# A change to a kernel

A Trainium2 kernel in raw Bass. Each change is traced through the code before it is run; then its result is given, and at the end why.

## The inputs

From the reference program:

~~~python
kernel_name = 'mk_cond_seq_d1_seqx_r4_3995c1'
~~~

The reference program's inputs, by name, type and shape:

~~~text
x: float32 [8, 512, 256]
cond_2048: float32 [8, 512]
mask_BxS_ff1: float32 [8, 512]
L0_cond_norm_w: float32 [256]
L0_cond_norm_b: float32 [256]
L0_cond_q_w: float32 [256, 256]
L0_cond_q_b: float32 [256]
L0_cond_k_w: float32 [256, 256]
L0_cond_k_b: float32 [256]
L0_cond_v_w: float32 [256, 256]
L0_cond_v_b: float32 [256]
L0_cond_emb_w: float32 [512, 512]
L0_cond_emb_b: float32 [512]
L0_cond_sb_norm_w: float32 [256]
L0_cond_sb_norm_b: float32 [256]
L0_cond_out_w: float32 [256, 256]
L0_cond_out_b: float32 [256]
~~~

## The kernel

This version passes the check below. Parts that the changes do not touch are left out, as marked.

~~~python
from contextlib import ExitStack
import concourse.bass as bass
from concourse import mybir
F32 = mybir.dt.float32
BF16 = mybir.dt.bfloat16
ALU = mybir.AluOpType
ACT = mybir.ActivationFunctionType
AXIS_X = mybir.AxisListType.X
P = 128
B, T, D = 8, 512, 256
HEADS = 16
HD = D // HEADS
TE = 512
EPS = 1e-5
MASKED = 1000000.0
CH = T // P
KD = D // P
KE = TE // P
GH = 4
NG = HEADS // GH
GC = GH * HD
STEPS = NG * CH
UNITS = STEPS * GH
MAX_LEAD = 7
P_SLOTS = 4
ST_BANKS = 2
MX_BANKS = 3
JOB_BANKS = 2
PARTS = 3
ROWS_PROD = 6 * HD
ROWS_MASK = ROWS_PROD + PARTS
ROWS_ALL = ROWS_MASK + 2
VW = 32
TWO_ONES = 1.0 + 0x3F80 / 2 ** 23
MID, END = range(2)
JOBS = [
# ... lines 37 to 42 left out
def jobs_at(step, place):
    return [n for n, j in enumerate(JOBS) if j[:2] == (step, place)]
def bank_of(unit, banks):
    return unit % banks if unit < UNITS - 1 else 1
def bank_before(unit, banks):
    return next(v for v in range(unit - 1, unit - UNITS, -1) if bank_of(v % UNITS, banks) == bank_of(unit, banks))
def exists(batch):
    return not isinstance(batch, int) or 0 <= batch < B
def job_exists(kind, i, db, b):
    if kind == "cturn" and i == NG:
        return exists(b + 1)
    return exists(b + db)
def wait(engine, semaphore, count):
    if not isinstance(count, int) or count > 0:
        engine.wait_ge(semaphore, count)
def wait_apart(engine, met, semaphore, count):
    if not isinstance(count, int):
        engine.wait_ge(met, 1)
    wait(engine, semaphore, count)
def attention_layer(nc, x, cond, mask, norm_w, norm_b, q_w, q_b, k_w, k_b, v_w, v_b,
                    emb_w, emb_b, sb_w, sb_b, out_w, out_b, out):
    with ExitStack() as ctx:
        def sb(name, shape, dt=F32):
            return ctx.enter_context(nc.sbuf_tensor(name, shape, dt))
        def psum(name, shape, dt=F32):
            return ctx.enter_context(nc.psum_tensor(name, shape, dt))
        def sem(name):
            return ctx.enter_context(nc.semaphore(name))
        w_qk = sb("w_qk", [P, KD, NG, 2 * GC])
        w_v = sb("w_v", [P, KD, D])
        w_o = sb("w_o", [P, KD, D])
        w_e = sb("w_e", [P, KE, 2 * D])
        nw_col = sb("nw_col", [P, KD])
        nb_col = sb("nb_col", [P, KD])
        nb_wide = sb("nb_wide", [P, KD, P])
        sbw_col = sb("sbw_col", [P, KD])
        sbb_col = sb("sbb_col", [P, KD])
        eb_col = sb("eb_col", [P, 2 * KD])
        qkb_col = sb("qkb_col", [P, NG])
        vb_row = sb("vb_row", [P, D])
        ob_row = sb("ob_row", [P, D])
        ident = sb("ident", [P, P])
        exponent = sb("exponent", [P, CH])
        cond_in = sb("cond_in", [B, TE])
        cond_tanh = sb("cond_tanh", [B, TE])
        cond_silu = sb("cond_silu", [B, TE])
        cond_t = sb("cond_t", [P, KE, B])
        emb_t = sb("emb_t", [P, 2 * KD, B])
        mod_a = sb("mod_a", [P, 2, KD, B])
        mod_b = sb("mod_b", [P, 2, KD, B])
        mod_now = sb("mod_now", [P, 4, KD])
        mask_in = sb("mask_in", [B, T])
        mask_bias = sb("mask_bias", [B, T])
        mask_rest = sb("mask_rest", [B, 2, T])
        mask_parts = sb("mask_parts", [B, PARTS, T], BF16)
        mask_col = sb("mask_col", [P, CH, B])
# ... lines 99 to 107 left out
        x_norm_t = sb("x_norm_t", [P, KD, T])
# ... lines 109 to 111 left out
        q_rows = sb("q_rows", [P, NG, GH, T], BF16)
        k_rows = sb("k_rows", [P, NG, GH, T], BF16)
# ... lines 114 to 128 left out
        h_tanh = sb("h_tanh", [P, KD, T])
        h_lin = sb("h_lin", [P, KD, T])
# ... lines 131 to 133 left out
        st_ps = [psum(f"st_ps{i}", [P, T]) for i in range(ST_BANKS)]
        mx_ps = [psum(f"mx_ps{i}", [P, T]) for i in range(MX_BANKS)]
        pv_ps = psum("pv_ps", [P, T])
        job_ps = [psum(f"job_ps{i}", [P, T]) for i in range(JOB_BANKS)]
        qk_dram = nc.dram_tensor("qk_dram", (NG, PARTS, HD, 2 * GH, T), BF16, kind="Internal").ap()
        mask_dram = nc.dram_tensor("mask_dram", (B, PARTS, T), BF16, kind="Internal").ap()
        x_loaded = sem("x_loaded")
        res_loaded = sem("res_loaded")
        cond_loaded = sem("cond_loaded")
        mask_loaded = sem("mask_loaded")
        weights_loaded = sem("weights_loaded")
        mask_saved = sem("mask_saved")
        parts_saved = [sem(f"parts_saved{i}") for i in range(PARTS)]
        rows_filled = [sem(f"rows_filled{i}") for i in range(NG)]
        max_filled = [sem(f"max_filled{i}") for i in range(NG)]
        out_saved = sem("out_saved")
        consts_ready = sem("consts_ready")
        q_preset = sem("q_preset")
        k_preset = sem("k_preset")
        wide_ready = sem("wide_ready")
        tanh_ready = sem("tanh_ready")
        bias_summed = sem("bias_summed")
        mask_turned = sem("mask_turned")
        silu_ready = sem("silu_ready")
        cond_turned = sem("cond_turned")
        cond_ready = sem("cond_ready")
        emb_ready = sem("emb_ready")
        emb_loaded = sem("emb_loaded")
        scaled = sem("scaled")
        maskp_ready = sem("maskp_ready")
        setup_chain = sem("setup_chain")
        pool_chain = sem("pool_chain")
        split_chain = sem("split_chain")
        setup_done = sem("setup_done")
# ... lines 168 to 178 left out
        xt_ready = sem("xt_ready")
# ... lines 180 to 188 left out
        x_norm_ready = sem("x_norm_ready")
# ... lines 190 to 193 left out
        mod_ready = sem("mod_ready")
# ... lines 195 to 200 left out
        def batch_of(view, batch):
            return view[bass.ds(batch, 1)].rearrange("a p c f -> (a p) c f")
        def emptied(kind, i, batch):
            if kind == "proj":
                return part0_ready, NG * batch + i + 1
            if kind == "yturn":
                return y_ready, NG * batch + i + 1
            if kind == "cturn":
                return max_split, NG * batch + i + 1
            of = {"xturn": xt_ready, "vproj": v_plain_ready, "hturn": h_lin_ready, "outp": out_ready}[kind]
            return of, 2 * batch + i + 1
# ... lines 212 to 220 left out
        def run(engine, body, stop=B - 1):
            for b in (-1, 0, 1):
                body(b)
            with engine.Fori(2, stop) as b:
                body(b)
            for b in range(stop, B + 1):
                body(b)
        block = ctx.enter_context(nc.Block())
        @block.tensor
        def _(pe):
            pe.wait_ge(weights_loaded, WEIGHT_DMAS * 16)
            pe.wait_ge(wide_ready, 1)
            for g in range(NG):
                for k in range(KD):
                    pe.matmul(st_ps[0][:, g:g + 1], w_qk[:, k, g, :], nb_col[:, k:k + 1],
                              start=(k == 0), stop=(k == KD - 1))
            for k in range(KD):
                mm = pe.matmul(st_ps[1][:, 0:D], nb_wide[:, k, :], w_v[:, k, :], start=(k == 0), stop=(k == KD - 1))
            mm.then_inc(bias_summed, 1)
            pe.wait_ge(scaled, 1)
            def embedding():
                pe.wait_ge(mask_loaded, 16)
                for c in range(CH):
                    mm = pe.transpose(mx_ps[1][:, c * B:(c + 1) * B], mask_in[:, c * P:(c + 1) * P], ident[0:B, 0:B])
                mm.then_inc(mask_turned, 1)
                pe.wait_ge(silu_ready, 1)
                for k in range(KE):
                    mm = pe.transpose(st_ps[1][:, k * B:(k + 1) * B], cond_silu[:, k * P:(k + 1) * P],
                                      ident[0:B, 0:B])
                mm.then_inc(cond_turned, 1)
                pe.wait_ge(cond_ready, 1)
                pe.wait_ge(emb_loaded, EMB_DMAS * 16)
                for m in range(2 * KD):
                    for k in range(KE):
                        mm = pe.matmul(mx_ps[0][:, m * B:(m + 1) * B], w_e[:, k, m * P:(m + 1) * P], cond_t[:, k, :],
                                       start=(k == 0), stop=(k == KE - 1))
                mm.then_inc(emb_ready, 1)
                pe.wait_ge(setup_done, 1)
            def max_unit(b, t, h):
                ahead = t + MAX_LEAD
                mb, step = (b, ahead) if ahead < STEPS else (b + 1, ahead - STEPS)
                if not exists(mb):
                    return
                g, c = step // CH, step % CH
                if c == 0 and h == 0:
                    pe.wait_ge(rows_filled[g], ROW_DMAS * 16 * (mb + 1))
                u = GH * step + h
                wait(pe, max_done, UNITS * mb + bank_before(u, MX_BANKS) + 1)
                pe.matmul(mx_ps[bank_of(u, MX_BANKS)][:, :], q_rows[0:ROWS_MASK, g, h, c * P:(c + 1) * P],
                          k_rows[0:ROWS_MASK, g, h, :], start=True, stop=True).then_inc(max_ready, 1)
            def st_unit(b, t, h):
                if not exists(b):
                    return
                g, c = t // CH, t % CH
                if c == 0 and h == 0:
                    pe.wait_ge(max_filled[g], 2 * 16 * (b + 1))
                u = GH * t + h
                wait(pe, exp_done, UNITS * b + bank_before(u, ST_BANKS) + 1)
                pe.matmul(st_ps[bank_of(u, ST_BANKS)][:, :], k_rows[0:ROWS_ALL, g, h, c * P:(c + 1) * P],
                          q_rows[0:ROWS_ALL, g, h, :], start=True, stop=True).then_inc(st_ready, 1)
            def pv_step(b, t):
                b, t = (b, t - 1) if t else (b - 1, STEPS - 1)
# ... lines 283 to 289 left out
                for h in range(GH):
                    mm = pe.matmul(pv_ps[VW * h:VW * (h + 1), :], v_rows[:, c, g * GH + h, :], probs[:, t % P_SLOTS, h, :],
                                   start=(c == 0), stop=(c == CH - 1), tile_position=(0, VW * h), skip_group_check=True)
                mm.then_inc(pv_done, 1)
            def job(at, b):
                _, _, kind, i, db = JOBS[at]
                if not job_exists(kind, i, db, b):
                    return
                ps, d = job_ps[at % JOB_BANKS], b + db
                freed = bank_freed(at, b)
                if freed:
                    wait(pe, *freed)
                if kind == "proj":
                    pe.wait_ge(xt_ready, KD * (d + 1))
                    for k in range(KD):
                        mm = pe.matmul(ps[:, :], w_qk[:, k, i, :], x_norm_t[:, k, :], start=(k == 0), stop=(k == KD - 1))
                elif kind == "vproj":
                    pe.wait_ge(xt_ready, KD * (d + 1))
                    for c in range(2):
                        tok = (2 * i + c) * P
                        for k in range(KD):
                            mm = pe.matmul(ps[:, c * D:(c + 1) * D], x_norm_t[:, k, tok:tok + P], w_v[:, k, :],
                                           start=(k == 0), stop=(k == KD - 1))
                elif kind == "xturn":
                    pe.wait_ge(x_norm_ready, CH * (d + 1))
                    for c in range(CH):
                        mm = pe.transpose(ps[:, c * P:(c + 1) * P], x_norm[:, c, i * P:(i + 1) * P], ident[:, :])
                elif kind == "cturn":
                    pe.wait_ge(max_done, GH * CH * (NG * d + i + 1))
                    mm = pe.transpose(ps[0:GH * CH, 0:P], negmax[:, i % 2, :], ident[:, :])
                elif kind == "yturn":
                    pe.wait_ge(yt_ready, NG * d + i + 1)
                    for c in range(CH):
                        mm = pe.transpose(ps[:, c * P:(c + 1) * P], y_t[:, c * P:(c + 1) * P], ident[:, :])
                elif kind == "hturn":
                    pe.wait_ge(y_norm_ready, CH * (d + 1))
                    for c in range(CH):
                        mm = pe.transpose(ps[:, c * P:(c + 1) * P], y_norm[:, c, i * P:(i + 1) * P], ident[:, :])
                else:
                    pe.wait_ge(h_ready, KD * (d + 1))
                    for c in range(2):
                        tok = (2 * i + c) * P
                        for k in range(KD):
                            mm = pe.matmul(ps[:, c * D:(c + 1) * D], h_t[:, k, tok:tok + P], w_o[:, k, :],
                                           start=(k == 0), stop=(k == KD - 1))
                mm.then_inc(turned[kind], 1)
            def body(b):
                for t in range(STEPS):
# ... lines 338 to 343 left out
                        st_unit(b, t, h)
                    for n in jobs_at(t, END):
                        job(n, b)
                    if t == 6 and isinstance(b, int) and b == -1:
                        embedding()
            run(pe, body)
        @block.scalar
        def _(act):
            act.wait_ge(cond_loaded, 16)
            act.activation(cond_tanh[:, :], cond_in[:, :], ACT.Tanh, scale=0.5).then_inc(tanh_ready, 1)
            act.wait_ge(scaled, 1)
            def exp_unit(b, t, h):
                if not exists(b):
                    return
                u = GH * t + h
                if h == 0:
                    wait(act, pv_done, STEPS * b + t - P_SLOTS + 1)
                act.wait_ge(st_ready, UNITS * b + u + 1)
                act.activation(probs[:, t % P_SLOTS, h, :], st_ps[bank_of(u, ST_BANKS)][:, :], ACT.Exp).then_inc(exp_done, 1)
            def read_job(at, b, half):
                _, _, kind, i, db = JOBS[at]
# ... lines 365 to 367 left out
                if kind == "proj" and half == 1:
                    wait(act, parts_saved[0], 16 * (NG * d + i))
                    act.activation(qk_parts[:, 0, :], ps[:, :], ACT.Identity,
                                   bias=qkb_col[:, i:i + 1]).then_inc(part0_ready, 1)
                elif kind == "hturn" and half == 1:
                    act.activation(h_lin[:, i, :], ps[:, :], ACT.Identity, bias=mod_now[:, 2, i:i + 1],
                                   scale=mod_now[:, 0, i:i + 1]).then_inc(h_lin_ready, 1)
                elif half == 1:
                    return
                elif kind == "proj":
                    act.wait_ge(turned["proj"], NG * d + i + 1)
                    wait(act, rest_ready, NG * d + i)
                    act.activation(qk_full[:, :], ps[:, :], ACT.Identity, bias=qkb_col[:, i:i + 1])
                elif kind == "xturn":
                    act.wait_ge(turned["xturn"], KD * d + i + 1)
                    wait(act, turned["proj"], NG * d)
                    act.copy(x_norm_t[:, i, :], ps[:, :]).then_inc(xt_ready, 1)
                elif kind == "vproj":
                    act.wait_ge(turned["vproj"], 2 * d + i + 1)
                    wait(act, v_biased_ready, NG * d)
                    act.copy(v_plain[:, 2 * i:2 * i + 2, :], ps[:, :].rearrange("p (c f) -> p c f", f=D)
                             ).then_inc(v_plain_ready, 1)
                elif kind == "hturn":
                    act.wait_ge(turned["hturn"], KD * d + i + 1)
                    act.wait_ge(mod_ready, d + 1)
                    wait(act, h_ready, KD * d)
                    act.activation(h_tanh[:, i, :], ps[:, :], ACT.Tanh, bias=mod_now[:, 3, i:i + 1],
                                   scale=mod_now[:, 1, i:i + 1])
                elif kind == "cturn":
                    g = i % NG
                    act.wait_ge(max_split, NG * d + i + 1)
                    for part in range(2):
                        act.dma_start(
# ... lines 401 to 403 left out
            def yt_copy(b, t):
                n = t // CH - 1
                b, g = (b, n) if n >= 0 else (b - 1, NG - 1)
                if not exists(b):
                    return
                act.wait_ge(pv_done, STEPS * b + CH * (g + 1))
                wait(act, turned["yturn"], NG * b + g)
                act.copy(y_t[:, :], pv_ps[:, :]).then_inc(yt_ready, 1)
            def body(b):
                for t in range(STEPS):
# ... lines 414 to 428 left out
            run(act, body)
        @block.vector
        def _(dve):
            dve.memset(k_rows[ROWS_PROD:P, :, :, :].bitcast(F32), TWO_ONES).then_inc(k_preset, 1)
            def scale_weights():
                dve.wait_ge(weights_loaded, WEIGHT_DMAS * 16)
                dve.wait_ge(bias_summed, 1)
                dve.tensor_tensor(qkb_col[:, :], qkb_col[:, :], st_ps[0][:, 0:NG], ALU.add)
                dve.tensor_tensor(vb_row[:, :], vb_row[:, :], st_ps[1][:, 0:D], ALU.add)
                for k in range(KD):
                    dve.tensor_scalar(w_qk[:, k, :, :], w_qk[:, k, :, :], nw_col[:, k:k + 1], None, ALU.mult)
                    dve.tensor_scalar(w_v[:, k, :], w_v[:, k, :], nw_col[:, k:k + 1], None, ALU.mult)
                dve.tensor_scalar(w_o[:, :, :], w_o[:, :, :], 0.5, None, ALU.mult).then_inc(scaled, 1)
            def mask_rows():
                dve.wait_ge(mask_loaded, 16)
                dve.tensor_scalar(mask_bias[:, :], mask_in[:, :], -1.0, MASKED, ALU.add, ALU.mult).then_inc(setup_chain, 1)
                dve.wait_ge(setup_chain, 1)
                dve.tensor_copy(mask_parts[:, 0, :], mask_bias[:, :]).then_inc(setup_chain, 1)
                dve.wait_ge(setup_chain, 2)
                dve.tensor_tensor(mask_rest[:, 0, :], mask_bias[:, :], mask_parts[:, 0, :], ALU.subtract).then_inc(setup_chain, 1)
                dve.wait_ge(setup_chain, 3)
                dve.tensor_copy(mask_parts[:, 1, :], mask_rest[:, 0, :]).then_inc(setup_chain, 1)
                dve.wait_ge(setup_chain, 4)
                dve.tensor_tensor(mask_rest[:, 1, :], mask_rest[:, 0, :], mask_parts[:, 1, :], ALU.subtract).then_inc(setup_chain, 1)
                dve.wait_ge(setup_chain, 5)
                dve.tensor_copy(mask_parts[:, 2, :], mask_rest[:, 1, :]).then_inc(maskp_ready, 1)
                dve.wait_ge(tanh_ready, 1)
                dve.scalar_tensor_tensor(cond_tanh[:, :], cond_tanh[:, :], 1.0, cond_in[:, :], ALU.add, ALU.mult
                                         ).then_inc(setup_chain, 1)
                dve.wait_ge(setup_chain, 6)
                dve.tensor_scalar(cond_silu[:, :], cond_tanh[:, :], 0.5, None, ALU.mult).then_inc(silu_ready, 1)
            def embedding():
                dve.wait_ge(mask_turned, 1)
                dve.tensor_copy(mask_col[:, :, :], mx_ps[1][:, 0:CH * B].rearrange("p (c b) -> p c b", b=B))
                dve.wait_ge(cond_turned, 1)
                dve.tensor_copy(cond_t[:, :, :], st_ps[1][:, 0:KE * B].rearrange("p (k b) -> p k b", b=B)).then_inc(cond_ready, 1)
                dve.wait_ge(emb_ready, 1)
                for m in range(2 * KD):
                    dve.tensor_scalar(emb_t[:, m, :], mx_ps[0][:, m * B:(m + 1) * B], eb_col[:, m:m + 1],
                                      1.0 if m < KD else 0.0, ALU.add, ALU.add).then_inc(setup_chain, 1)
                dve.wait_ge(setup_chain, 6 + 2 * KD)
                for k in range(KD):
                    dve.tensor_scalar(mod_a[:, 0, k, :], emb_t[:, k, :], sbw_col[:, k:k + 1], None, ALU.mult)
                    dve.scalar_tensor_tensor(mod_b[:, 0, k, :], emb_t[:, k, :], sbb_col[:, k:k + 1], emb_t[:, KD + k, :],
                                             ALU.mult, ALU.add).then_inc(setup_chain, 1)
                dve.wait_ge(setup_chain, 6 + 3 * KD)
                dve.tensor_scalar(mod_a[:, 1, :, :], mod_a[:, 0, :, :], 0.5, None, ALU.mult)
                dve.tensor_scalar(mod_b[:, 1, :, :], mod_b[:, 0, :, :], 0.5, None, ALU.mult).then_inc(setup_done, 1)
            def max_unit(b, t, h):
                ahead = t + MAX_LEAD
                mb, step = (b, ahead) if ahead < STEPS else (b + 1, ahead - STEPS)
                if not exists(mb):
                    return
                g, c = step // CH, step % CH
                if c == 0 and h == 0:
                    wait(dve, turned["cturn"], NG * mb + g - 1)
                dve.wait_ge(max_ready, UNITS * mb + GH * step + h + 1)
                dve.tensor_reduce(negmax[:, g % 2, h * CH + c:h * CH + c + 1], mx_ps[bank_of(GH * step + h, MX_BANKS)][:, :],
                                  AXIS_X, ALU.max, negate=True).then_inc(max_done, 1)
            def stats(src, raw, c):
                dve.bn_stats(raw[:, c, :], src[:, c, :]).then_inc(bn_ready, 1)
            def moments(raw, mv, negmean, vareps, ready, nth):
                dve.wait_ge(bn_ready, 2 * CH * nth + CH)
                dve.memset(spacer[:, :], 0.0)
                for c in range(CH):
                    dve.bn_aggr(mv[:, c, :], raw[:, c, :]).then_inc(bn_ready, 1)
                dve.wait_ge(bn_ready, 2 * CH * (nth + 1))
                dve.tensor_scalar(negmean[:, :], mv[:, :, 0], -1.0, None, ALU.mult)
                dve.tensor_scalar(vareps[:, :], mv[:, :, 1], EPS, None, ALU.add).then_inc(ready, 1)
# ... lines 498 to 557 left out
            def y_stat(b, t, h):
                if not exists(b - 1):
                    return
                if t == 3:
                    if h == 0:
                        dve.wait_ge(y_ready, NG * b)
                        wait(dve, y_norm_ready, CH * (b - 1))
                    stats(y, y_stats, h)
                elif h == 0:
                    moments(y_stats, y_mv, y_negmean, y_vareps, y_stat_ready, nth_stats(b, 1))
            def body(b):
                for t in range(STEPS):
# ... lines 570 to 587 left out
                        if t in (3, 4):
                            y_stat(b, t, h)
                    if t == 1 and isinstance(b, int) and b == -1:
                        scale_weights()
                        mask_rows()
                    if t == 6 and isinstance(b, int) and b == -1:
                        embedding()
            def nth_stats(b, which):
                if not isinstance(b, int):
                    return 2 * b + which
                return sum(exists(i + 1) + exists(i - 1) for i in range(-1, b)) + (which if exists(b + 1) else 0)
            run(dve, body)
        @block.gpsimd
        def _(pool):
            pool.memset(ident[:, :], 1.0).then_inc(pool_chain, 1)
            pool.memset(exponent[:, :], -0.5)
            pool.wait_ge(pool_chain, 1)
            pool.affine_select(ident[:, :], ident[:, :], pattern=[[-1, P]], compare_op=ALU.is_equal, fill=0.0,
                               base=0, channel_multiplier=1).then_inc(consts_ready, 1)
            pool.wait_ge(consts_ready, 1)
            pool.memset(q_rows[ROWS_PROD:P, :, :, :].bitcast(F32), TWO_ONES).then_inc(q_preset, 1)
            pool.wait_ge(q_preset, 1)
            pool.wait_ge(weights_loaded, WEIGHT_DMAS * 16)
            pool.tensor_copy(nb_wide[:, :, :], nb_col[:, :].unsqueeze(2).broadcast_to((P, KD, P))).then_inc(wide_ready, 1)
            def preset_values():
                pool.memset(v_rows[:, :, :, :], 0.0).then_inc(pool_chain, 1)
                pool.wait_ge(pool_chain, 2)
                pool.memset(v_rows[:, :, :, HD:HD + 1], 1.0).then_inc(pool_chain, 1)
                pool.wait_ge(pool_chain, 3)
            def norm(src, dst, negmean, vareps, rstd, stat_ready, rstd_ready, norm_ready, d):
                pool.wait_ge(stat_ready, d + 1)
                pool.tensor_tensor(rstd[:, :], vareps[:, :], exponent[:, :], ALU.pow).then_inc(rstd_ready, 1)
                wait_apart(pool, wide_ready, rstd_ready, d + 1)
                for c in range(CH):
                    pool.tensor_scalar(dst[:, c, :], src[:, c, :], negmean[:, c:c + 1], rstd[:, c:c + 1],
                                       ALU.add, ALU.mult).then_inc(norm_ready, 1)
            def take_rest(b, i, db):
                if not exists(b + db):
                    return
                n = NG * (b + db) + i
                pool.wait_ge(part0_ready, n + 1)
                wait(pool, part1_ready, n)
                wait(pool, part2_ready, n)
                pool.tensor_tensor(qk_rest[:, :], qk_full[:, :], qk_parts[:, 0, :], ALU.subtract).then_inc(rest_ready, 1)
            def take_part2(b, i, db):
                if not exists(b + db):
                    return
                n = NG * (b + db) + i
                pool.wait_ge(part1_ready, n + 1)
                wait(pool, parts_saved[2], 16 * n)
                pool.tensor_tensor(qk_parts[:, 2, :], qk_rest[:, :], qk_parts[:, 1, :], ALU.subtract).then_inc(part2_ready, 1)
            def values(b, g):
                if not exists(b):
                    return
                n = NG * b + g
                pool.wait_ge(v_plain_ready, 2 * (b + 1))
                wait(pool, v_ready, n)
                pool.tensor_tensor(v_biased[:, :, :], v_plain[:, :, g * GC:(g + 1) * GC],
                                   vb_row[:, g * GC:(g + 1) * GC].unsqueeze(1).broadcast_to((P, CH, GC)),
                                   ALU.add).then_inc(v_biased_ready, 1)
                pool.wait_ge(v_biased_ready, n + 1)
                wait(pool, pv_done, STEPS * (b - 1) + CH * (g + 1))
                pool.tensor_tensor(v_rows[:, :, g * GH:(g + 1) * GH, 0:HD],
                                   v_biased[:, :, :].rearrange("p c (h l) -> p c h l", l=HD),
                                   mask_now[:, :].unsqueeze(2).unsqueeze(3).broadcast_to((P, CH, GH, HD)),
                                   ALU.mult).then_inc(v_ready, 1)
            def body(b):
                take_rest(b, 3, 0)
                if exists(b + 1):
                    wait(pool, turned["xturn"], KD * (b + 1))
                    norm(x_in, x_norm, x_negmean, x_vareps, x_rstd, x_stat_ready, x_rstd_ready, x_norm_ready, b + 1)
                take_part2(b, 3, 0)
                if isinstance(b, int) and b == -1:
                    preset_values()
                values(b, 3)
                if exists(b - 1):
                    wait(pool, turned["hturn"], KD * (b - 1))
                    norm(y, y_norm, y_negmean, y_vareps, y_rstd, y_stat_ready, y_rstd_ready, y_norm_ready, b - 1)
                    wait(pool, h_lin_ready, KD * (b - 1))
                    for n, src in enumerate((mod_a, mod_b)):
                        mm = pool.tensor_copy(mod_now[:, 2 * n:2 * n + 2, :],
                                              src[:, :, :, bass.ds(b - 1, 1)].rearrange("p a k b -> p a (k b)"))
                    mm.then_inc(mod_ready, 1)
                for g in range(NG - 1):
                    take_rest(b, g, 1)
                    take_part2(b, g, 1)
                    if g == 0 and exists(b + 1):
                        wait(pool, v_ready, NG * (b + 1))
                        if isinstance(b, int) and b == -1:
                            pool.wait_ge(setup_done, 1)
                        pool.tensor_copy(mask_now[:, :], mask_col[:, :, bass.ds(b + 1, 1)].rearrange("p c b -> p (c b)")
                                         ).then_inc(now_ready, 1)
                        pool.wait_ge(now_ready, b + 2)
                    values(b + 1, g)
                    if g == 0 and exists(b - 1):
                        pool.wait_ge(res_loaded, 16 * b)
                        pool.tensor_tensor(x_res[:, :, :], x_res[:, :, :],
                                           ob_row[:, :].unsqueeze(1).broadcast_to((P, CH, D)), ALU.add).then_inc(res_ready, 1)
            run(pool, body)
        @block.sync
        def _(sp):
            for c in range(X_DMAS):
                sp.dma_start(x_in[:, 2 * c:2 * c + 2, :], batch_of(x_dram, 0)[:, 2 * c:2 * c + 2, :]).then_inc(x_loaded, 16)
            with nc.allow_non_contiguous_dma(reason="small vectors, once"):
                loads = [(nb_col[:, :], norm_b.rearrange("(k p) -> p k", p=P)),
                         (nw_col[:, :], norm_w.rearrange("(k p) -> p k", p=P))]
                for k in range(KD):
                    for n, w in enumerate((q_w, k_w)):
                        loads.append((w_qk[:, k, :, n * GC:(n + 1) * GC],
                                      w[k * P:(k + 1) * P, :].rearrange("p (g c) -> p g c", c=GC)))
                for n, src in enumerate((q_b, k_b)):
                    loads.append((qkb_col[n * GC:(n + 1) * GC, :], src.rearrange("(g c) -> c g", c=GC)))
                loads.append((w_v[:, :, :], v_w.rearrange("(k p) n -> p k n", p=P)))
                loads.append((vb_row[:, :], v_b.rearrange("(a n) -> a n", a=1).broadcast_to((P, D))))
                loads.append((w_o[:, :, :], out_w.rearrange("(k p) n -> p k n", p=P)))
                assert len(loads) == WEIGHT_DMAS
                for dst, src in loads:
                    sp.dma_start(dst, src).then_inc(weights_loaded, 16)
                sp.dma_start(mask_in[:, :], mask[:, :]).then_inc(mask_loaded, 16)
                sp.dma_start(cond_in[:, :], cond[:, :]).then_inc(cond_loaded, 16)
                loads = [(sbw_col[:, :], sb_w.rearrange("(k p) -> p k", p=P)),
                         (sbb_col[:, :], sb_b.rearrange("(k p) -> p k", p=P)),
                         (eb_col[:, :], emb_b.rearrange("(k p) -> p k", p=P)),
                         (ob_row[:, :], out_b.rearrange("(a n) -> a n", a=1).broadcast_to((P, D))),
                         (w_e[:, :, :], emb_w.rearrange("(k p) n -> p k n", p=P))]
                assert len(loads) == EMB_DMAS
                for dst, src in loads:
                    sp.dma_start(dst, src).then_inc(emb_loaded, 16)
            sp.wait_ge(maskp_ready, 1)
            sp.dma_start(mask_dram[:, :, :], mask_parts[:, :, :]).then_inc(mask_saved, 16)
            sp.wait_ge(mask_saved, 16)
            sp.wait_ge(q_preset, 1)
            sp.wait_ge(k_preset, 1)
            def spread(b, i, db):
                d = b + db
# ... lines 723 to 725 left out
                for part, ready in enumerate((part0_ready, part1_ready, part2_ready)):
                    sp.wait_ge(ready, n + 1)
                    sp.dma_start(qk_dram[i, part].rearrange("l h t -> h l t"), qk_parts[:, part, :]
                                 ).then_inc(parts_saved[part], 16)
# ... lines 730 to 741 left out
            def store(b, i):
                if not exists(b):
                    return
                wait_apart(sp, maskp_ready, out_ready, 2 * b + i + 1)
                sp.dma_start(batch_of(out_dram, b)[:, 2 * i:2 * i + 2, :], out_sb[:, 2 * i:2 * i + 2, :]
                             ).then_inc(out_saved, 16)
            def body(b):
# ... lines 749 to 752 left out
                if exists(b + 2):
                    wait_apart(sp, maskp_ready, x_norm_ready, CH * (b + 2))
                    for c in range(X_DMAS):
                        sp.dma_start(x_in[:, 2 * c:2 * c + 2, :], batch_of(x_dram, b + 2)[:, 2 * c:2 * c + 2, :]
# ... lines 757 to 759 left out
                for i in range(2):
                    if exists(b - 1):
                        wait_apart(sp, maskp_ready, out_ready, 2 * (b - 1) + i + 1)
                        sp.dma_start(batch_of(out_dram, b - 1)[:, 2 * i:2 * i + 2, :], out_sb[:, 2 * i:2 * i + 2, :]
                                     ).then_inc(out_saved, 16)
                    if i == 0:
                        spread(b, 2, 1)
            run(sp, body, B - 2)
            sp.wait_ge(out_saved, 2 * 16 * B)
X_DMAS = 2
WEIGHT_DMAS = 2 + 2 * KD + 2 + 3
EMB_DMAS = 5
ROW_DMAS = 7
_INS = ["x", "cond_2048", "mask_BxS_ff1", "L0_cond_norm_w", "L0_cond_norm_b", "L0_cond_q_w", "L0_cond_q_b",
        "L0_cond_k_w", "L0_cond_k_b", "L0_cond_v_w", "L0_cond_v_b", "L0_cond_emb_w", "L0_cond_emb_b",
        "L0_cond_sb_norm_w", "L0_cond_sb_norm_b", "L0_cond_out_w", "L0_cond_out_b"]
def kernel(**inputs):
# ... lines 777 to 782 left out
    for name in _INS:
        a = _np.ascontiguousarray(inputs[name])
        arrays[f"in_{name}"] = a
        args.append(nc.dram_tensor(f"in_{name}", a.shape, _mybir.dt.from_np(a.dtype), kind="ExternalInput").ap())
    args.append(nc.dram_tensor("out_0", (B, T, D), F32, kind="ExternalOutput").ap())
# ... lines 788 to 791 left out
~~~

## The check

Each version is built for the chip and then run in the instruction-level simulator with its race detector on. The run must end, and the outputs must be finite and agree with the reference within bounds. A version can fail by a data race, a semaphore race, a deadlock, NaN or inf, wrong values, a read of memory that it has not written, or a refusal by the build. The simulator fills memory that was never written with NaN and refuses most reads of bytes that still belong to an earlier tile.

## Change 1, to the kernel above

~~~diff
--- before.py
+++ after.py
@@ -74,7 +74,6 @@
         w_e = sb("w_e", [P, KE, 2 * D])
         nw_col = sb("nw_col", [P, KD])
         nb_col = sb("nb_col", [P, KD])
-        nb_wide = sb("nb_wide", [P, KD, P])
         sbw_col = sb("sbw_col", [P, KD])
         sbb_col = sb("sbb_col", [P, KD])
         eb_col = sb("eb_col", [P, 2 * KD])
@@ -88,9 +87,9 @@
         cond_silu = sb("cond_silu", [B, TE])
         cond_t = sb("cond_t", [P, KE, B])
         emb_t = sb("emb_t", [P, 2 * KD, B])
-        mod_a = sb("mod_a", [P, 2, KD, B])
-        mod_b = sb("mod_b", [P, 2, KD, B])
-        mod_now = sb("mod_now", [P, 4, KD])
+        mod_full = sb("mod_full", [P, 2, KD, B])
+        mod_half = sb("mod_half", [P, 2, KD, B])
+        mod_now = sb("mod_now", [P, 2, KD])
         mask_in = sb("mask_in", [B, T])
         mask_bias = sb("mask_bias", [B, T])
         mask_rest = sb("mask_rest", [B, 2, T])
@@ -141,6 +140,7 @@
         res_loaded = sem("res_loaded")
         cond_loaded = sem("cond_loaded")
         mask_loaded = sem("mask_loaded")
+        norm_loaded = sem("norm_loaded")
         weights_loaded = sem("weights_loaded")
         mask_saved = sem("mask_saved")
         parts_saved = [sem(f"parts_saved{i}") for i in range(PARTS)]
@@ -150,16 +150,14 @@
         consts_ready = sem("consts_ready")
         q_preset = sem("q_preset")
         k_preset = sem("k_preset")
-        wide_ready = sem("wide_ready")
         tanh_ready = sem("tanh_ready")
-        bias_summed = sem("bias_summed")
         mask_turned = sem("mask_turned")
+        mask_col_ready = sem("mask_col_ready")
         silu_ready = sem("silu_ready")
         cond_turned = sem("cond_turned")
         cond_ready = sem("cond_ready")
         emb_ready = sem("emb_ready")
         emb_loaded = sem("emb_loaded")
-        scaled = sem("scaled")
         maskp_ready = sem("maskp_ready")
         setup_chain = sem("setup_chain")
         pool_chain = sem("pool_chain")
@@ -228,34 +226,23 @@
         block = ctx.enter_context(nc.Block())
         @block.tensor
         def _(pe):
-            pe.wait_ge(weights_loaded, WEIGHT_DMAS * 16)
-            pe.wait_ge(wide_ready, 1)
-            for g in range(NG):
-                for k in range(KD):
-                    pe.matmul(st_ps[0][:, g:g + 1], w_qk[:, k, g, :], nb_col[:, k:k + 1],
-                              start=(k == 0), stop=(k == KD - 1))
-            for k in range(KD):
-                mm = pe.matmul(st_ps[1][:, 0:D], nb_wide[:, k, :], w_v[:, k, :], start=(k == 0), stop=(k == KD - 1))
-            mm.then_inc(bias_summed, 1)
-            pe.wait_ge(scaled, 1)
+            pe.wait_ge(consts_ready, 1)
+            pe.wait_ge(mask_loaded, 16)
+            for c in range(CH):
+                mm = pe.transpose(st_ps[0][:, c * B:(c + 1) * B], mask_in[:, c * P:(c + 1) * P], ident[0:B, 0:B])
+            mm.then_inc(mask_turned, 1)
+            pe.wait_ge(silu_ready, 1)
+            for k in range(KE):
+                mm = pe.transpose(st_ps[1][:, k * B:(k + 1) * B], cond_silu[:, k * P:(k + 1) * P], ident[0:B, 0:B])
+            mm.then_inc(cond_turned, 1)
             def embedding():
-                pe.wait_ge(mask_loaded, 16)
-                for c in range(CH):
-                    mm = pe.transpose(mx_ps[1][:, c * B:(c + 1) * B], mask_in[:, c * P:(c + 1) * P], ident[0:B, 0:B])
-                mm.then_inc(mask_turned, 1)
-                pe.wait_ge(silu_ready, 1)
-                for k in range(KE):
-                    mm = pe.transpose(st_ps[1][:, k * B:(k + 1) * B], cond_silu[:, k * P:(k + 1) * P],
-                                      ident[0:B, 0:B])
-                mm.then_inc(cond_turned, 1)
                 pe.wait_ge(cond_ready, 1)
                 pe.wait_ge(emb_loaded, EMB_DMAS * 16)
                 for m in range(2 * KD):
                     for k in range(KE):
-                        mm = pe.matmul(mx_ps[0][:, m * B:(m + 1) * B], w_e[:, k, m * P:(m + 1) * P], cond_t[:, k, :],
+                        mm = pe.matmul(st_ps[0][:, m * B:(m + 1) * B], w_e[:, k, m * P:(m + 1) * P], cond_t[:, k, :],
                                        start=(k == 0), stop=(k == KE - 1))
                 mm.then_inc(emb_ready, 1)
-                pe.wait_ge(setup_done, 1)
             def max_unit(b, t, h):
                 ahead = t + MAX_LEAD
                 mb, step = (b, ahead) if ahead < STEPS else (b + 1, ahead - STEPS)
@@ -274,6 +261,8 @@
                 g, c = t // CH, t % CH
                 if c == 0 and h == 0:
                     pe.wait_ge(max_filled[g], 2 * 16 * (b + 1))
+                    if isinstance(b, int) and b == 0 and g == 0:
+                        pe.wait_ge(setup_done, 1)
                 u = GH * t + h
                 wait(pe, exp_done, UNITS * b + bank_before(u, ST_BANKS) + 1)
                 pe.matmul(st_ps[bank_of(u, ST_BANKS)][:, :], k_rows[0:ROWS_ALL, g, h, c * P:(c + 1) * P],
@@ -300,6 +289,8 @@
                 if freed:
                     wait(pe, *freed)
                 if kind == "proj":
+                    if isinstance(d, int) and d == 0 and i == 0:
+                        pe.wait_ge(weights_loaded, WEIGHT_DMAS * 16)
                     pe.wait_ge(xt_ready, KD * (d + 1))
                     for k in range(KD):
                         mm = pe.matmul(ps[:, :], w_qk[:, k, i, :], x_norm_t[:, k, :], start=(k == 0), stop=(k == KD - 1))
@@ -344,14 +335,14 @@
                         st_unit(b, t, h)
                     for n in jobs_at(t, END):
                         job(n, b)
-                    if t == 6 and isinstance(b, int) and b == -1:
+                    if t == 5 and isinstance(b, int) and b == -1:
                         embedding()
             run(pe, body)
         @block.scalar
         def _(act):
             act.wait_ge(cond_loaded, 16)
             act.activation(cond_tanh[:, :], cond_in[:, :], ACT.Tanh, scale=0.5).then_inc(tanh_ready, 1)
-            act.wait_ge(scaled, 1)
+            act.wait_ge(norm_loaded, 2 * 16)
             def exp_unit(b, t, h):
                 if not exists(b):
                     return
@@ -370,7 +361,7 @@
                     act.activation(qk_parts[:, 0, :], ps[:, :], ACT.Identity,
                                    bias=qkb_col[:, i:i + 1]).then_inc(part0_ready, 1)
                 elif kind == "hturn" and half == 1:
-                    act.activation(h_lin[:, i, :], ps[:, :], ACT.Identity, bias=mod_now[:, 2, i:i + 1],
+                    act.activation(h_lin[:, i, :], ps[:, :], ACT.Identity, bias=mod_now[:, 1, i:i + 1],
                                    scale=mod_now[:, 0, i:i + 1]).then_inc(h_lin_ready, 1)
                 elif half == 1:
                     return
@@ -381,7 +372,8 @@
                 elif kind == "xturn":
                     act.wait_ge(turned["xturn"], KD * d + i + 1)
                     wait(act, turned["proj"], NG * d)
-                    act.copy(x_norm_t[:, i, :], ps[:, :]).then_inc(xt_ready, 1)
+                    act.activation(x_norm_t[:, i, :], ps[:, :], ACT.Identity, bias=nb_col[:, i:i + 1],
+                                   scale=nw_col[:, i:i + 1]).then_inc(xt_ready, 1)
                 elif kind == "vproj":
                     act.wait_ge(turned["vproj"], 2 * d + i + 1)
                     wait(act, v_biased_ready, NG * d)
@@ -391,8 +383,8 @@
                     act.wait_ge(turned["hturn"], KD * d + i + 1)
                     act.wait_ge(mod_ready, d + 1)
                     wait(act, h_ready, KD * d)
-                    act.activation(h_tanh[:, i, :], ps[:, :], ACT.Tanh, bias=mod_now[:, 3, i:i + 1],
-                                   scale=mod_now[:, 1, i:i + 1])
+                    act.activation(h_tanh[:, i, :], ps[:, :], ACT.Tanh, bias=mod_now[:, 1, i:i + 1],
+                                   scale=mod_now[:, 0, i:i + 1])
                 elif kind == "cturn":
                     g = i % NG
                     act.wait_ge(max_split, NG * d + i + 1)
@@ -429,51 +421,43 @@
             run(act, body)
         @block.vector
         def _(dve):
-            dve.memset(k_rows[ROWS_PROD:P, :, :, :].bitcast(F32), TWO_ONES).then_inc(k_preset, 1)
-            def scale_weights():
-                dve.wait_ge(weights_loaded, WEIGHT_DMAS * 16)
-                dve.wait_ge(bias_summed, 1)
-                dve.tensor_tensor(qkb_col[:, :], qkb_col[:, :], st_ps[0][:, 0:NG], ALU.add)
-                dve.tensor_tensor(vb_row[:, :], vb_row[:, :], st_ps[1][:, 0:D], ALU.add)
-                for k in range(KD):
-                    dve.tensor_scalar(w_qk[:, k, :, :], w_qk[:, k, :, :], nw_col[:, k:k + 1], None, ALU.mult)
-                    dve.tensor_scalar(w_v[:, k, :], w_v[:, k, :], nw_col[:, k:k + 1], None, ALU.mult)
-                dve.tensor_scalar(w_o[:, :, :], w_o[:, :, :], 0.5, None, ALU.mult).then_inc(scaled, 1)
             def mask_rows():
                 dve.wait_ge(mask_loaded, 16)
                 dve.tensor_scalar(mask_bias[:, :], mask_in[:, :], -1.0, MASKED, ALU.add, ALU.mult).then_inc(setup_chain, 1)
-                dve.wait_ge(setup_chain, 1)
+                dve.wait_ge(setup_chain, 2)
                 dve.tensor_copy(mask_parts[:, 0, :], mask_bias[:, :]).then_inc(setup_chain, 1)
-                dve.wait_ge(setup_chain, 2)
+                dve.wait_ge(setup_chain, 3)
                 dve.tensor_tensor(mask_rest[:, 0, :], mask_bias[:, :], mask_parts[:, 0, :], ALU.subtract).then_inc(setup_chain, 1)
-                dve.wait_ge(setup_chain, 3)
+                dve.wait_ge(setup_chain, 4)
                 dve.tensor_copy(mask_parts[:, 1, :], mask_rest[:, 0, :]).then_inc(setup_chain, 1)
-                dve.wait_ge(setup_chain, 4)
+                dve.wait_ge(setup_chain, 5)
                 dve.tensor_tensor(mask_rest[:, 1, :], mask_rest[:, 0, :], mask_parts[:, 1, :], ALU.subtract).then_inc(setup_chain, 1)
-                dve.wait_ge(setup_chain, 5)
+                dve.wait_ge(setup_chain, 6)
                 dve.tensor_copy(mask_parts[:, 2, :], mask_rest[:, 1, :]).then_inc(maskp_ready, 1)
+                dve.memset(k_rows[ROWS_PROD:P, :, :, :].bitcast(F32), TWO_ONES).then_inc(k_preset, 1)
+            def silu_of_cond():
                 dve.wait_ge(tanh_ready, 1)
                 dve.scalar_tensor_tensor(cond_tanh[:, :], cond_tanh[:, :], 1.0, cond_in[:, :], ALU.add, ALU.mult
                                          ).then_inc(setup_chain, 1)
-                dve.wait_ge(setup_chain, 6)
+                dve.wait_ge(setup_chain, 1)
                 dve.tensor_scalar(cond_silu[:, :], cond_tanh[:, :], 0.5, None, ALU.mult).then_inc(silu_ready, 1)
-            def embedding():
                 dve.wait_ge(mask_turned, 1)
-                dve.tensor_copy(mask_col[:, :, :], mx_ps[1][:, 0:CH * B].rearrange("p (c b) -> p c b", b=B))
+                dve.tensor_copy(mask_col[:, :, :], st_ps[0][:, 0:CH * B].rearrange("p (c b) -> p c b", b=B)
+                                ).then_inc(mask_col_ready, 1)
                 dve.wait_ge(cond_turned, 1)
                 dve.tensor_copy(cond_t[:, :, :], st_ps[1][:, 0:KE * B].rearrange("p (k b) -> p k b", b=B)).then_inc(cond_ready, 1)
+            def embedding():
                 dve.wait_ge(emb_ready, 1)
                 for m in range(2 * KD):
-                    dve.tensor_scalar(emb_t[:, m, :], mx_ps[0][:, m * B:(m + 1) * B], eb_col[:, m:m + 1],
+                    dve.tensor_scalar(emb_t[:, m, :], st_ps[0][:, m * B:(m + 1) * B], eb_col[:, m:m + 1],
                                       1.0 if m < KD else 0.0, ALU.add, ALU.add).then_inc(setup_chain, 1)
                 dve.wait_ge(setup_chain, 6 + 2 * KD)
                 for k in range(KD):
-                    dve.tensor_scalar(mod_a[:, 0, k, :], emb_t[:, k, :], sbw_col[:, k:k + 1], None, ALU.mult)
-                    dve.scalar_tensor_tensor(mod_b[:, 0, k, :], emb_t[:, k, :], sbb_col[:, k:k + 1], emb_t[:, KD + k, :],
+                    dve.tensor_scalar(mod_full[:, 0, k, :], emb_t[:, k, :], sbw_col[:, k:k + 1], None, ALU.mult)
+                    dve.scalar_tensor_tensor(mod_full[:, 1, k, :], emb_t[:, k, :], sbb_col[:, k:k + 1], emb_t[:, KD + k, :],
                                              ALU.mult, ALU.add).then_inc(setup_chain, 1)
                 dve.wait_ge(setup_chain, 6 + 3 * KD)
-                dve.tensor_scalar(mod_a[:, 1, :, :], mod_a[:, 0, :, :], 0.5, None, ALU.mult)
-                dve.tensor_scalar(mod_b[:, 1, :, :], mod_b[:, 0, :, :], 0.5, None, ALU.mult).then_inc(setup_done, 1)
+                dve.tensor_scalar(mod_half[:, :, :, :], mod_full[:, :, :, :], 0.5, None, ALU.mult).then_inc(setup_done, 1)
             def max_unit(b, t, h):
                 ahead = t + MAX_LEAD
                 mb, step = (b, ahead) if ahead < STEPS else (b + 1, ahead - STEPS)
@@ -588,9 +572,9 @@
                         if t in (3, 4):
                             y_stat(b, t, h)
                     if t == 1 and isinstance(b, int) and b == -1:
-                        scale_weights()
+                        silu_of_cond()
                         mask_rows()
-                    if t == 6 and isinstance(b, int) and b == -1:
+                    if t == 7 and isinstance(b, int) and b == -1:
                         embedding()
             def nth_stats(b, which):
                 if not isinstance(b, int):
@@ -605,11 +589,10 @@
             pool.affine_select(ident[:, :], ident[:, :], pattern=[[-1, P]], compare_op=ALU.is_equal, fill=0.0,
                                base=0, channel_multiplier=1).then_inc(consts_ready, 1)
             pool.wait_ge(consts_ready, 1)
-            pool.memset(q_rows[ROWS_PROD:P, :, :, :].bitcast(F32), TWO_ONES).then_inc(q_preset, 1)
-            pool.wait_ge(q_preset, 1)
-            pool.wait_ge(weights_loaded, WEIGHT_DMAS * 16)
-            pool.tensor_copy(nb_wide[:, :, :], nb_col[:, :].unsqueeze(2).broadcast_to((P, KD, P))).then_inc(wide_ready, 1)
-            def preset_values():
+            def presets():
+                pool.wait_ge(x_norm_ready, CH)
+                pool.memset(q_rows[ROWS_PROD:P, :, :, :].bitcast(F32), TWO_ONES).then_inc(q_preset, 1)
+                pool.wait_ge(q_preset, 1)
                 pool.memset(v_rows[:, :, :, :], 0.0).then_inc(pool_chain, 1)
                 pool.wait_ge(pool_chain, 2)
                 pool.memset(v_rows[:, :, :, HD:HD + 1], 1.0).then_inc(pool_chain, 1)
@@ -617,7 +600,7 @@
             def norm(src, dst, negmean, vareps, rstd, stat_ready, rstd_ready, norm_ready, d):
                 pool.wait_ge(stat_ready, d + 1)
                 pool.tensor_tensor(rstd[:, :], vareps[:, :], exponent[:, :], ALU.pow).then_inc(rstd_ready, 1)
-                wait_apart(pool, wide_ready, rstd_ready, d + 1)
+                wait_apart(pool, consts_ready, rstd_ready, d + 1)
                 for c in range(CH):
                     pool.tensor_scalar(dst[:, c, :], src[:, c, :], negmean[:, c:c + 1], rstd[:, c:c + 1],
                                        ALU.add, ALU.mult).then_inc(norm_ready, 1)
@@ -658,23 +641,23 @@
                     norm(x_in, x_norm, x_negmean, x_vareps, x_rstd, x_stat_ready, x_rstd_ready, x_norm_ready, b + 1)
                 take_part2(b, 3, 0)
                 if isinstance(b, int) and b == -1:
-                    preset_values()
+                    presets()
                 values(b, 3)
                 if exists(b - 1):
                     wait(pool, turned["hturn"], KD * (b - 1))
                     norm(y, y_norm, y_negmean, y_vareps, y_rstd, y_stat_ready, y_rstd_ready, y_norm_ready, b - 1)
                     wait(pool, h_lin_ready, KD * (b - 1))
-                    for n, src in enumerate((mod_a, mod_b)):
-                        mm = pool.tensor_copy(mod_now[:, 2 * n:2 * n + 2, :],
-                                              src[:, :, :, bass.ds(b - 1, 1)].rearrange("p a k b -> p a (k b)"))
-                    mm.then_inc(mod_ready, 1)
+                    if isinstance(b, int) and b == 1:
+                        pool.wait_ge(setup_done, 1)
+                    pool.tensor_copy(mod_now[:, :, :], mod_half[:, :, :, bass.ds(b - 1, 1)].rearrange("p a k b -> p a (k b)")
+                                     ).then_inc(mod_ready, 1)
                 for g in range(NG - 1):
                     take_rest(b, g, 1)
                     take_part2(b, g, 1)
                     if g == 0 and exists(b + 1):
                         wait(pool, v_ready, NG * (b + 1))
                         if isinstance(b, int) and b == -1:
-                            pool.wait_ge(setup_done, 1)
+                            pool.wait_ge(mask_col_ready, 1)
                         pool.tensor_copy(mask_now[:, :], mask_col[:, :, bass.ds(b + 1, 1)].rearrange("p c b -> p (c b)")
                                          ).then_inc(now_ready, 1)
                         pool.wait_ge(now_ready, b + 2)
@@ -689,27 +672,25 @@
             for c in range(X_DMAS):
                 sp.dma_start(x_in[:, 2 * c:2 * c + 2, :], batch_of(x_dram, 0)[:, 2 * c:2 * c + 2, :]).then_inc(x_loaded, 16)
             with nc.allow_non_contiguous_dma(reason="small vectors, once"):
-                loads = [(nb_col[:, :], norm_b.rearrange("(k p) -> p k", p=P)),
-                         (nw_col[:, :], norm_w.rearrange("(k p) -> p k", p=P))]
-                for k in range(KD):
-                    for n, w in enumerate((q_w, k_w)):
-                        loads.append((w_qk[:, k, :, n * GC:(n + 1) * GC],
-                                      w[k * P:(k + 1) * P, :].rearrange("p (g c) -> p g c", c=GC)))
+                for dst, src in ((nb_col, norm_b), (nw_col, norm_w)):
+                    sp.dma_start(dst[:, :], src.rearrange("(k p) -> p k", p=P)).then_inc(norm_loaded, 16)
+                sp.dma_start(cond_in[:, :], cond[:, :]).then_inc(cond_loaded, 16)
+                sp.dma_start(mask_in[:, :], mask[:, :]).then_inc(mask_loaded, 16)
+                loads = [(w_qk[:, k, :, n * GC:(n + 1) * GC], w[k * P:(k + 1) * P, :].rearrange("p (g c) -> p g c", c=GC))
+                         for k in range(KD) for n, w in enumerate((q_w, k_w))]
                 for n, src in enumerate((q_b, k_b)):
                     loads.append((qkb_col[n * GC:(n + 1) * GC, :], src.rearrange("(g c) -> c g", c=GC)))
                 loads.append((w_v[:, :, :], v_w.rearrange("(k p) n -> p k n", p=P)))
                 loads.append((vb_row[:, :], v_b.rearrange("(a n) -> a n", a=1).broadcast_to((P, D))))
-                loads.append((w_o[:, :, :], out_w.rearrange("(k p) n -> p k n", p=P)))
                 assert len(loads) == WEIGHT_DMAS
                 for dst, src in loads:
                     sp.dma_start(dst, src).then_inc(weights_loaded, 16)
-                sp.dma_start(mask_in[:, :], mask[:, :]).then_inc(mask_loaded, 16)
-                sp.dma_start(cond_in[:, :], cond[:, :]).then_inc(cond_loaded, 16)
                 loads = [(sbw_col[:, :], sb_w.rearrange("(k p) -> p k", p=P)),
                          (sbb_col[:, :], sb_b.rearrange("(k p) -> p k", p=P)),
                          (eb_col[:, :], emb_b.rearrange("(k p) -> p k", p=P)),
                          (ob_row[:, :], out_b.rearrange("(a n) -> a n", a=1).broadcast_to((P, D))),
-                         (w_e[:, :, :], emb_w.rearrange("(k p) n -> p k n", p=P))]
+                         (w_e[:, :, :], emb_w.rearrange("(k p) n -> p k n", p=P)),
+                         (w_o[:, :, :], out_w.rearrange("(k p) n -> p k n", p=P))]
                 assert len(loads) == EMB_DMAS
                 for dst, src in loads:
                     sp.dma_start(dst, src).then_inc(emb_loaded, 16)
@@ -767,8 +748,8 @@
             run(sp, body, B - 2)
             sp.wait_ge(out_saved, 2 * 16 * B)
 X_DMAS = 2
-WEIGHT_DMAS = 2 + 2 * KD + 2 + 3
-EMB_DMAS = 5
+WEIGHT_DMAS = 2 * KD + 2 + 2
+EMB_DMAS = 6
 ROW_DMAS = 7
 _INS = ["x", "cond_2048", "mask_BxS_ff1", "L0_cond_norm_w", "L0_cond_norm_b", "L0_cond_q_w", "L0_cond_q_b",
         "L0_cond_k_w", "L0_cond_k_b", "L0_cond_v_w", "L0_cond_v_b", "L0_cond_emb_w", "L0_cond_emb_b",
~~~

### Trace

1. The diff in order.
 - Buffers: `nb_wide` removed; `mod_a`/`mod_b` become `mod_full`/`mod_half`, and `mod_now` shrinks to [P, 2, KD].
 - Semaphores: `norm_loaded` and `mask_col_ready` added; `wide_ready`, `bias_summed` and `scaled` removed.
 - PE: bias matmuls removed. Mask and cond transposes go before the body, into `st_ps[0]` and `st_ps[1]`. Embedding matmuls go to `st_ps[0]` at t=5. The `setup_done` wait moves to the first `st_unit`, and `weights_loaded` to proj i=0, d=0.
 - ACT: waits `norm_loaded` 32, applies `nw_col`/`nb_col` in xturn, and takes both hturn operand pairs from `mod_now` 0 and 1.
 - DVE: `scale_weights` removed, `silu_of_cond` before `mask_rows`, renumbered `setup_chain`, embedding at t=7.
 - Pool: q memset moves into `presets`; new waits on `mask_col_ready` and `setup_done`; one `mod_now` copy.
 - SP: loads regrouped, with `WEIGHT_DMAS` and `EMB_DMAS` changed.

2. Does the algebra still hold? Before, the projections multiplied the plain normalised x by nw-scaled weights and added nb·W to the bias. Now `x_norm_t = nw*x + nb` per feature: after the transpose, partition p of chunk i is feature i*128+p, and `nb_col` is loaded "(k p) -> p k", so column i matches. Every reader of `x_norm_t` (proj, vproj) used the scaled weights before, so both change consistently. Before, h_lin used the full pair (indices 2 and 0) with `w_o` times 0.5; now h_lin uses the half pair with raw `w_o`. The factor moves from one linear place to another. The tanh took the half pair, formerly indices 3 and 1; now bias `mod_now[:,1]` and scale `mod_now[:,0]`, since `mod_full[:,0]` is the scale and `[:,1]` the shift. The values agree.

3. The `setup_chain` count, by hand. `silu_of_cond` runs first: its `scalar_tensor_tensor` gives 1 and the wait is 1. `mask_rows`: bias 2 (wait 2), copy 3 (wait 3), subtract 4 (wait 4), copy 5 (wait 5), subtract 6 (wait 6). Embedding adds 2*KD=4, giving 10 against 6+4. The KD loop adds 2, giving 12 against 6+6. All increments are on DVE alone. The uncounted `mod_full[:, 0, k, :]` writes precede a counted op on DVE's queue, which the Trainium skill's TensorE page calls strict FIFO, so count 12 covers them.

4. DMA counts. Weight loads: 2*KD=4 matrices, 2 biases, `w_v`, `vb_row`, 8 in all; `2 * KD + 2 + 2` = 8. Embedding loads: sbw, sbb, eb, ob, w_e, w_o = 6. `norm_loaded` receives two DMAs and is awaited at 32, the full sum, which meets the DMA page's rule that only the complete count means landed data.

5. Who guards each loaded operand now?
 - `nw_col`, `nb_col`: only ACT reads them, after `act.wait_ge(norm_loaded, 2 * 16)`.
 - `qkb_col`: ACT reads it after `turned["proj"]`, which follows PE's `weights_loaded` wait at proj 0.
 - `vb_row`: Pool's first `values(0, 0)` comes after `take_rest(-1, 0, 1)`, which waits `part0_ready` 1, again behind proj 0.
 - `w_o`: outp is on PE, which has already passed `emb_loaded` 96.
 - `ob_row`: Pool first reads it at b=1, after its `setup_done` wait in that body; that descends from `emb_ready` and so from `emb_loaded`.
 - `eb_col`, `sbw_col`, `sbb_col`: DVE reads them after `emb_ready`.
 - `w_v`: vproj has no wait of its own. It is covered if proj 0 of batch 0 precedes vproj of batch 0 on PE. That order is in `JOBS`, whose lines are left out, so it cannot be settled; it stays a residual risk.

6. PSUM bank `st_ps[0]`. PE writes mask columns 0:32, then increments `mask_turned`. DVE copies them to `mask_col`, then copies `cond_t` from `st_ps[1]` and increments `cond_ready`. PE's embedding waits `cond_ready`, so both DVE reads are finished before the matmuls rewrite bank 0. Meanwhile cond transposes write only bank 1, and DVE reads that one after `cond_turned`. The embedding groups open one after another, each k loop complete before the next `start`, so clearing bits harms no open group. DVE reads after `emb_ready`.

7. Can attention scores overwrite bank 0 early? The first `st_unit` is b=0, t=0, h=0, with g=0, c=0; it waits `setup_done` before its matmul. `setup_done` is behind every DVE read of `st_ps[0]` and `st_ps[1]`. Its `exp_done` count is -2+1, so no wait there, and the new one carries the order. Max units begin at b=-1, t=9 in `mx_ps`, which setup no longer touches.

8. Deadlock. PE preamble needs `consts_ready` (Pool, no dependency), `mask_loaded`, then `silu_ready`. DVE gives `silu_ready` at t=1 after `tanh_ready`, and ACT gives that from `cond_loaded`. DVE then waits `mask_turned`, already issued ahead of PE's `silu_ready` wait, and `cond_turned`, which follows from `silu_ready`. DVE could reach t=1 formerly with PE still outside its body, since PE waited on `scaled`; so its earlier steps need no PE job. At t=5 PE needs `cond_ready` and SP loads, and DVE waits for it at t=7; PE no longer halts for `setup_done` there. Here, moving the producer earlier and the consumer later adds no cycle: `cond_ready` comes from DVE at t=1, the loads from SP, and PE first waits `setup_done` at b=0. SP waits `maskp_ready`, `q_preset`, `k_preset`; Pool's `presets` needs `x_norm_ready` 4, from its own norm of batch 0, fed by x loads issued before anything else.

9. Pool constants. `exponent` is written before `affine_select`, whose completion gives `consts_ready`, awaited before the norm. The GPSIMD page says each core takes its next instruction only after its share of the last, so completion of `affine_select` on all cores covers that memset. `wait_apart(pool, consts_ready, ...)` uses a semaphore already at 1 and incremented once. The q memset on partitions 96:128 is awaited by SP before rows are spread, and k likewise through `k_preset`. `ident` is now awaited directly by PE; formerly `wide_ready` carried that.

10. Modulation and mask. `mask_now` at b=-1 waits `mask_col_ready`, incremented by the copy itself. `mod_now` is first written at b=1 under `setup_done`; `mod_half[:, :, :, ds]` is [P,2,KD,1], rearranged to [P,2,KD], matching. Rewrites wait `h_lin_ready` KD*(b-1), after the ACT reads. All new operands are SBUF for Pool; ACT's [P,1] scale and bias are legal with a PSUM input.

11. Weighing. The riskiest new access is the embedding matmul into `st_ps[0]` between the mask copy and the first scores; `pe.wait_ge(cond_ready, 1)` and `pe.wait_ge(setup_done, 1)` close it. What stays open is only the unseen position of vproj relative to proj 0. No printed line shows a fault, so the forecast is a pass.

Verdict before the run: it passes the check (chance of passing: 82 in 100).

### Result

The version passed the check.

## Why change 1 passed

A near version failed with a data race:

~~~text
RaceCondition: Serialization hazard (Pool instruction with Q7 core 6 writing SBUF partitions 96-111 then Pool instruction with Q7 core 0 writing SBUF partitions 96-111): the earlier instruction is Pool instruction #13 and engine Pool is only synchronized with Pool instructions through #9 when the current instruction issues; two Q7 cores both reading, or both writing, the same 16 SBUF partitions at the same time can corrupt data and hang the Pool engine (seen on trn2 hardware). Make the Pool engine wait for the earlier instruction's completion before it issues the current one.
Earlier instruction:
[cut]
~~~

From that version to this one:

~~~diff
--- before.py
+++ after.py
@@ -591,4 +591,5 @@
             pool.wait_ge(consts_ready, 1)
             def presets():
+                pool.wait_ge(x_norm_ready, CH)
                 pool.memset(q_rows[ROWS_PROD:P, :, :, :].bitcast(F32), TWO_ONES).then_inc(q_preset, 1)
                 pool.wait_ge(q_preset, 1)
~~~

The rule, from the message: two Q7 cores must not both write, or both read, the same 16 SBUF partitions at once. In a Pool instruction the cores are counted from the operand's start partition. `q_rows[ROWS_PROD:P, ...]` starts at 6*16 = 96, so core 0 writes partitions 96-111. The norm's `tensor_scalar` into `x_norm` starts at 0, so core 6 writes them.

The change moves that memset into `presets()`. At b = -1 `take_part2(b, 3, 0)` returns at once, so the four norm instructions come directly before it. The buffers differ; the cores still clash. `pool.wait_ge(x_norm_ready, CH)` holds the memset until all four increments have arrived, and batch 0's norm gives exactly 4.

The near version differs only by lacking that line. Its message names instruction #13, with Pool synchronized through #9. These are likely the last `tensor_scalar` and the `pow` awaited through `rstd_ready`, four instructions apart. Core 0 could start the memset while core 6 was still writing.

In the kernel before the change, `pool.wait_ge(consts_ready, 1)` stood right before the memset and covered the start-0 instructions ahead of it. In the changed version, `pool.wait_ge(q_preset, 1)` after the memset guards the return to start 0 at `v_rows`. The simulator pass covers only the simulator's rules; no chip run is shown.

The trace in hindsight. The outcome was reached, but the real risk was not closed. Step 8 met the `x_norm_ready` 4 wait only as a possible deadlock, and step 9 treated the q memset on 96:128 only as data awaited by SP. Neither compared its start partition with the norm's. Step 11 ranked the embedding matmul into `st_ps[0]` as riskiest; its waits do close it. Steps 3, 4 and 7 recount correctly: 12, 8 and 6, and -1. Step 5 left the order of vproj and proj 0 open because `JOBS` is left out. Step 10's claim about rewriting `mod_now` after the ACT reads also rests partly on the unprinted ACT body. The pass settles both for the simulator.

To carry over. When a Pool instruction whose operand starts at a partition other than 0 is moved, check that Pool waits for the completion of neighbouring instructions with another start partition, even when they touch different buffers.
